# A change to a kernel

A Trainium2 kernel in raw Bass. Each change is traced through the code before it is run; then its result is given, and at the end why.

## The inputs

From the reference program:

~~~python
kernel_name = 'mk_perceiver_d1_seqx_r8_1e314c'
~~~

The reference program's inputs, by name, type and shape:

~~~text
x: float32 [1, 128, 512]
ctx_4096: float32 [1, 2048, 512]
L0_xattn_Wq: float32 [512, 512]
L0_xattn_Wk: float32 [512, 128]
L0_xattn_Wv: float32 [512, 128]
L0_xattn_Wo: float32 [512, 512]
L0_attn_in_proj_w: float32 [18560, 512]
L0_attn_conv_w: float32 [10240, 1, 4]
L0_attn_conv_b: float32 [10240]
L0_attn_dt_bias: float32 [128]
L0_attn_D: float32 [128]
L0_attn_norm_w: float32 [8192]
L0_attn_out_proj_w: float32 [512, 8192]
L0_ffn_W_gate: float32 [512, 8]
L0_ffn_b_gate: float32 [8]
L0_ffn_W_e: float32 [8, 512, 512]
L0_ffn_b_e: float32 [8, 512]
~~~

## The kernel

This version passes the check below. Parts that the changes do not touch are left out, as marked.

~~~python
from contextlib import ExitStack
import concourse.bass as bass
from concourse import mybir
F32 = mybir.dt.float32
BF16 = mybir.dt.bfloat16
F32R = mybir.dt.float32r
ALU = mybir.AluOpType
ACT = mybir.ActivationFunctionType
AX = mybir.AxisListType
P = 128
DM = 512
KC = DM // P
SK = 2048
HD = 16
KVH = 8
REP = 4
NKB = SK // P
KCOLS, QCOLS = SK, REP * P
SLOTS = 3
PAIRS = [(0, 0), (0, 1), (0, 2), (1, 0), (1, 1), (2, 0)]
KROWS = HD * len(PAIRS)
MROWS = 2
WARM = 9
KQ_LOADS = 12 * 16
KQ_EARLY = 12 * 16
KQ_REST = 6 * 16
SCALE = float(HD) ** -0.5
QN = 2
SBANKS = (4, 5, 7)
def score_bank(s, b):
    return SBANKS[(b + 2 * s) % 3]
NG = 8
GH = 16
GB = 8
HB = GB // 2
TAPS = 4
PADW = P + TAPS - 1
GROUP = GB * P
NPAR = 8
DT_MIN, DT_MAX = 0.001, 100.0
CPARTS = 3
NE = 8
EPS = 1e-5
C_ID, C_TRI, C_A, C_COMB, C_LT, C_END = 0, 128, 256, 384, 416, 480
def build(nc, d):
    ctx = ExitStack()
    with ctx:
        def sb(name, shape, dt=F32):
            return ctx.enter_context(nc.sbuf_tensor(name, shape, dt))
        def sem(name):
            return ctx.enter_context(nc.semaphore(name))
        res = sb("res", [P, DM])
        xn = sb("xn", [P, DM])
        xT = sb("xT", [P, KC, P])
# ... lines 55 to 65 left out
        dA = sb("dA", [P, P])
        csl = sb("csl", [P, P], BF16)
        csr = sb("csr", [P, GH * P], BF16)
        sqs = sb("sqs", [P, P])
        small = sb("small", [P, 160])
        wx = sb("wx", [P, GB, KC, P])
        wg = sb("wg", [P, GB, KC, P])
        ps = ctx.enter_context(nc.psum_tensor("ps", [P, 8, 512], F32))
        ident = cst[:, C_ID:C_ID + P]
        tri = cst[:, C_TRI:C_TRI + P]
        acoef = cst[:, C_A:C_A + P]
        comb = cst[:, C_COMB:C_COMB + 32]
        lower = cst[:, C_LT:C_LT + NE * NE].rearrange("p (e j) -> p e j", e=NE)
# ... lines 79 to 92 left out
        rank = small[:, 72:80]
        wsel = small[:, 80:88]
        B = sb("arena_b", [P, 12288])
        with ExitStack() as early:
            wo = early.enter_context(nc.sbuf_tensor("wo", [P, GB * DM], F32))
            bc = early.enter_context(nc.sbuf_tensor("bc", [P, 2048], F32))
            A = early.enter_context(nc.sbuf_tensor("arena_a", [P, 20480], F32))
        wo_l = sb("wo_low", [P, GB, DM], F32R)
        yw_h = sb("yw_high", [P, GB, P], F32R)
        yw_l = sb("yw_low", [P, GB, P], F32R)
        wo_h = sb("wo_high", [P, GB, DM], F32R)
        we = sb("we", [P, NE, KC, DM])
        wc_v = wo[:, :].rearrange("p (b k f) -> p b k f", b=GB, k=KC)
        wo_v = wo[:, :].rearrange("p (b n) -> p b n", b=GB)
        def carve(arena, sizes):
            at, out = 0, []
            for n in sizes:
                out.append(arena[:, at:at + n])
                at += n
            assert at <= arena.shape[1], (at, arena.shape)
            return out
# ... lines 114 to 155 left out
        ld_par, ld_wdt, ld_wx, ld_wg, ld_wo, ld_we, ld_be = map(
            sem, ["ld_par", "ld_wdt", "ld_wx", "ld_wg", "ld_wo", "ld_we", "ld_be"])
# ... lines 158 to 163 left out
        ln_step, rstd_ready, xt_psum, xt_copied = map(sem, ["ln_step", "rstd_ready", "xt_psum", "xt_copied"])
# ... lines 165 to 176 left out
        xtok_psum, xdt_ready, xd_ready, gate_psum, sg_done, y_psum, u_done, yg_ready = map(
            sem, ["xtok_psum", "xdt_ready", "xd_ready", "gate_psum", "sg_done", "y_psum", "u_done", "yg_ready"])
        sq_done, sqs_ready, ss_psum, gvar_ready, grstd_ready, yw_ready, o_psum, o_added = map(
            sem, ["sq_done", "sqs_ready", "ss_psum", "gvar_ready", "grstd_ready", "yw_ready", "o_psum", "o_added"])
        woh_ready, wol_ready, ywh_ready, ywl_ready = map(sem, ["woh_ready", "wol_ready", "ywh_ready", "ywl_ready"])
        wol3_ready = sem("wol3_ready")
        lg_psum, gate_step, e_psum, t_ready, r_ready, e_added = map(
            sem, ["lg_psum", "gate_step", "e_psum", "t_ready", "r_ready", "e_added"])
        halves = (slice(0, DM // 2), slice(DM // 2, DM))
        chunks = [(slice(512 * n, 512 * n + 512), n) for n in range(4)]
        chunks.insert(QN, (slice(KCOLS, KCOLS + QCOLS), 7))
        block = ctx.enter_context(nc.Block())
        @block.sync
        def _(sp):
# ... lines 191 to 199 left out
            sp.dma_start(wv, d["wv"]).then_inc(ld_wv, 16)
            def stack(i, cols, n, first, count, same, done):
                s = i % SLOTS
                rows = slice(HD * i, HD * i + HD)
                for c in range(count):
                    part = first if same else first + c
                    sp.dma_start(kq[HD * (n + c):HD * (n + c + 1), s, cols],
                                 parts[rows, part, cols]).then_inc(done, 16)
            def stack_q(i, done):
                for n, count in ((0, 3), (3, 2), (5, 1)):
                    stack(i, slice(KCOLS, KCOLS + QCOLS), n, 0, count, same=False, done=done)
            def stack_k(i, done, cols=slice(0, KCOLS)):
                for n, part in ((0, 0), (3, 1), (5, 2)):
                    stack(i, cols, n, part, 3 - part, same=True, done=done)
# ... lines 214 to 247 left out
            def stack_cs(g):
                sp.dma_start(csl[CPARTS:CPARTS + GH * CPARTS, :],
                             d["cs"][bass.ds(g * GH, GH)].rearrange("h c n -> (h c) n")).then_inc(ld_cs, 16)
                sp.dma_start(csr[0:CPARTS, :].rearrange("c (h n) -> c h n", h=GH),
                             d["cs"][bass.ds(g * GH, GH)].rearrange("h c n -> c h n")).then_inc(ld_cs, 16)
# ... lines 253 to 259 left out
            def load_expert(e):
                sp.dma_start(we[:, bass.ds(e, 1)].rearrange("p o k n -> p (o k) n"),
                             d["we"][bass.ds(e, 1)].rearrange("o p k n -> (o p) k n")).then_inc(ld_we, 16)
# ... lines 263 to 293 left out
            def rstd_of(n):
                pool.wait_ge(ln_step, n * 4 + 3)
                pool.tensor_tensor(rstd, vareps, neghalf, ALU.pow).then_inc(rstd_ready, 1)
# ... lines 297 to 302 left out
            def v_slot(i, s):
                pool.tensor_copy(vw[:, s, :, 0:HD],
vall[:, :, i, :]).then_inc(vslot_ready, 1)
# ... lines 306 to 312 left out
            def conv_params(n):
                pool.tensor_copy(cpar[:], par[:, bass.ds(n, 1), :].rearrange("p o (b c) -> p (o b) c", c=NPAR)
                                 ).then_inc(cpar_set, 1)
            pool.wait_ge(ld_par, 48)
            def skip_term(g, first=False):
                pool.wait_ge(silu_done, g * 2 + 6)
                if not first:
                    pool.wait_ge(sqs_ready, g)
                dcol = par[:, bass.ds(g + 2, 1), :].rearrange("p o (b c) -> p (o b) c", c=NPAR)[:, :, 5:6]
                pool.tensor_tensor(xd, xs, dcol.to_broadcast([P, GB, P]), ALU.mult).then_inc(xd_ready, 1)
            def norm_weight(g, first=False):
                if not first:
                    pool.wait_ge(o_psum, g)
                for h in range(2):
                    pool.wait_ge(yg_ready, g * 2 + h + 1)
                    wcol = par[:, bass.ds(g + 2, 1), HB * NPAR * h:HB * NPAR * (h + 1)].rearrange(
                        "p o (b c) -> p (o b) c", c=NPAR)[:, :, 6:7]
                    at = slice(HB * h, HB * h + HB)
                    pool.tensor_tensor(yw[:, at], yg[:, at], wcol.to_broadcast([P, HB, P]),
                                       ALU.mult).then_inc(yw_ready, 1)
            def weights_low(g, q):
                pool.wait_ge(woh_ready, g * 4 + (q + 1))
                pool.tensor_tensor(wo_l[:, 2 * q:2 * q + 2], wo_v[:, 2 * q:2 * q + 2],
                                   wo_h[:, 2 * q:2 * q + 2], ALU.subtract).then_inc(wol_ready, 1)
            def group_rstd(g):
                pool.wait_ge(gvar_ready, g + 1)
                pool.tensor_tensor(grstd, gvar, neghalf, ALU.pow).then_inc(grstd_ready, 1)
            def group(g, first=False, last=False):
                if not first:
                    norm_weight(g - 1, first=isinstance(g, int) and g == 1)
                if not first:
                    weights_low(g - 1, 1)
                    weights_low(g - 1, 2)
                    group_rstd(g - 1)
                skip_term(g, first)
                if not last:
                    if not first:
                        pool.wait_ge(conv_step, g * 24 + 72)
                    conv_params(g + 3)
                weights_low(g, 0)
            group(0, first=True)
            group(1)
            with pool.Fori(2, NG - 1) as g:
                group(g)
            group(NG - 1, last=True)
            norm_weight(NG - 1)
            weights_low(NG - 1, 1)
            weights_low(NG - 1, 2)
            group_rstd(NG - 1)
            rstd_of(2)
        @block.scalar
        def _(act):
            def second_part(n):
                act.wait_ge(residual, n + 1)
                act.activation(parts[:, 1, chunks[n][0]], resid[:, chunks[n][0]], ACT.Copy).then_inc(part2, 1)
            for n in range(5):
                act.wait_ge(qk_psum, n + 1)
                act.activation(parts[:, 0, chunks[n][0]], ps[:, chunks[n][1], :], ACT.Copy).then_inc(part1, 1)
                second_part(n)
            for t in range(4):
                act.wait_ge(v_psum, t + 1)
                act.activation(vall[:, t * 4:t * 4 + 4], ps[:, 4 + t % 2, :].rearrange(
                    "p (b h c) -> p b h c", b=4, h=KVH), ACT.Copy).then_inc(v_copied, 1)
            def take_maxima(i, s):
                act.wait_ge(m_rows, i + 1)
                act.activation(kq[KROWS:KROWS + MROWS, s, KCOLS:],
                               ps[KROWS:KROWS + MROWS, score_bank((s + 2) % SLOTS, NKB), :], ACT.Copy).then_inc(m_copied, 1)
            def save_pv(i):
                act.wait_ge(pv_groups, i * 4 + 4)
                act.activation(pvs[:, bass.ds(i, 1)].rearrange("p o n -> p (o n)"), ps[:, 6, :],
                               ACT.Copy).then_inc(pv_saved, 1)
            def attend(i, s, first=False, last=False):
                for b in range(NKB):
                    if b == 2 and not first:
                        save_pv(i - 1)
                    if b == NKB - 1 and not last:
                        take_maxima(i + 1, (s + 1) % SLOTS)
                    act.wait_ge(scores, i * NKB + b + 1)
                    if not first or b >= 8:
                        act.wait_ge(pv_groups, i * 4 + b // 4 - 1)
                    act.activation(pb[:, b % 8], ps[:, score_bank(s, b), :], ACT.Exp, scale=SCALE).then_inc(probs, 1)
# ... lines 394 to 404 left out
            def take(n, h, banks, cp, free=None):
                act.wait_ge(proj_psum, n * 2 + h + 1)
                if free is not None:
                    act.wait_ge(conv_step, free)
                act.activation(pre[:, HB * h:HB * h + HB, TAPS - 1:],
                               ps[:, banks + h, :].rearrange("p (b n) -> p b n", b=HB),
                               ACT.Copy).then_inc(pre_ready, 1)
                for b in range(HB):
                    act.activation(xs[:, HB * h + b], ps[:, banks + h, P * b:P * b + P], ACT.Identity,
                                   scale=cp[:, HB * h + b, 3:4], bias=cp[:, HB * h + b, 4:5]).then_inc(tap_done, 1)
            def silu(n, h, to):
                act.wait_ge(conv_step, n * 24 + 12 * h + 12)
                act.activation(to[:, HB * h:HB * h + HB], xs[:, HB * h:HB * h + HB],
                               ACT.Silu).then_inc(silu_done, 1)
# ... lines 419 to 423 left out
                    silu(n - 1, h, to)
                    act.wait_ge(silu_done, 2 * n + h - 1)
                    take(n, h, banks, par_v[:, n], free=24 * (n - 1) + 12 * (h + 1))
            def square(g):
                act.wait_ge(yg_ready, g * 2 + 2)
                act.activation(xd, yg, ACT.Square).then_inc(sq_done, 1)
            def weights_high(g):
                act.wait_ge(ld_wo, g * 16 + 32)
                for q in range(4):
                    act.activation(wo_h[:, 2 * q:2 * q + 2], wo_v[:, 2 * q:2 * q + 2],
                                   ACT.Copy).then_inc(woh_ready, 1)
            def operand_high(g):
                for h in range(2):
                    act.wait_ge(yw_ready, g * 2 + h + 1)
                    act.activation(yw_h[:, HB * h:HB * h + HB], yw[:, HB * h:HB * h + HB],
                                   ACT.Copy).then_inc(ywh_ready, 1)
            def clamps(g, cs, first=False):
                if first:
                    act.wait_ge(cs_stored, 16)
                else:
                    act.wait_ge(y_psum, g * 2)
                for c in cs:
                    act.wait_ge(seg_psum, g * 4 + c + 1)
                    act.activation(em[:, c], ps[:, 4 + c % 2, :].rearrange("p (h n) -> p h n", h=4),
                                   ACT.Relu, scale=-1.0).then_inc(clamped, 1)
            def decays(g):
                for c in range(4):
                    act.wait_ge(clamped, g * 4 + c + 1)
                    act.activation(em[:, c], em[:, c], ACT.Exp, scale=-1.0).then_inc(decay_done, 1)
            def group(g, first=False):
                if not first:
                    square(g - 1)
                    operand_high(g - 1)
                    act.wait_ge(cpar_set, g)
                    act.wait_ge(xtok_psum, g * 2)
                    act.wait_ge(xd_ready, g)
                    for h in range(2):
                        take(g + 2, h, 0, cpar, free=g * 24 + (24 + 12 * (h + 1)))
                        clamps(g, (2 * h, 2 * h + 1))
                else:
                    clamps(g, range(4), first=True)
                for h in range(2):
                    silu(g + 2, h, xs)
                decays(g)
                if not first:
                    act.wait_ge(yg_ready, g * 2)
                for h in range(2):
                    act.wait_ge(gate_psum, g * 2 + h + 1)
                    act.activation(sg[:, HB * h:HB * h + HB],
                                   ps[:, 2 + h, :].rearrange("p (b n) -> p b n", b=HB),
                                   ACT.Silu).then_inc(sg_done, 1)
                weights_high(g)
            group(0, first=True)
            with act.Fori(1, NG) as g:
                group(g)
            square(NG - 1)
            operand_high(NG - 1)
            def expert(e, s, first=False, cols=slice(0, DM), h=0):
                act.wait_ge(t_ready, e + h + 1)
                if not first:
                    act.wait_ge(e_added, e - 1)
                act.activation(re_[:, s, cols], te[:, s, cols], ACT.Relu,
                               scale=wsel[:, bass.ds(e, 1)]).then_inc(r_ready, 1)
            act.wait_ge(gate_step, 7)
            for e in (0, 1):
                expert(e, e, first=True)
            with act.Fori(1, NE // 2 - 1) as pair:
                for u in range(2):
                    expert(pair * 2 + u, u)
            expert(NE - 2, 0)
            for h in range(2):
                expert(NE - 1, 1, cols=halves[h], h=h)
        @block.vector
        def _(dve):
            def layer_norm(n):
                dve.bn_stats(stats, res[:]).then_inc(ln_step, 1)
                dve.wait_ge(ln_step, n * 4 + 1)
                dve.bn_aggr(mv2, stats).then_inc(ln_step, 1)
                dve.wait_ge(ln_step, n * 4 + 2)
                dve.tensor_scalar(vareps, small[:, 7:8], EPS, None, ALU.add).then_inc(ln_step, 1)
                dve.wait_ge(rstd_ready, n + 1)
                dve.tensor_scalar(xn[:], res[:], mean, rstd, ALU.subtract, ALU.mult).then_inc(ln_step, 1)
            def take_transposed(n, bank):
                dve.wait_ge(xt_psum, n + 1)
                dve.tensor_copy(xT[:], ps[:, bank, :].rearrange("p (k n) -> p k n", k=KC)).then_inc(xt_copied, 1)
            dve.memset(xT[:, 0:2], 0.0).then_inc(warm_set, 1)
            dve.wait_ge(ld_x, 16)
            layer_norm(0)
# ... lines 512 to 514 left out
            def third_part(n):
                dve.wait_ge(part2, n + 1)
                dve.tensor_tensor(parts[:, 2, chunks[n][0]], resid[:, chunks[n][0]], parts[:, 1, chunks[n][0]],
                                  ALU.subtract).then_inc(part3, 1)
# ... lines 519 to 563 left out
            def step(n):
                dve.wait_ge(dt_step, n)
# ... lines 566 to 587 left out
            def conv(n, h, cp):
                dve.wait_ge(pre_ready, n * 2 + h + 1)
                for k in reversed(range(TAPS - 1)):
                    for j in range(HB):
                        b = HB * h + j
                        if k == TAPS - 2:
                            dve.wait_ge(tap_done, n * 8 + (b + 1))
                        else:
                            dve.wait_ge(conv_step, n * 24 + (12 * h + HB * (TAPS - 3 - k) + j + 1))
                        dve.scalar_tensor_tensor(xs[:, b], pre[:, b, k:k + P], cp[:, b, k:k + 1],
                                                 xs[:, b], ALU.mult, ALU.add).then_inc(conv_step, 1)
            def cs_parts():
                dve.wait_ge(cs_psum, 1)
                dve.tensor_copy(csparts[:, 0], ps[:, 7, P:2 * P]).then_inc(cs_step, 1)
                dve.wait_ge(cs_step, 1)
                dve.tensor_tensor(csres, ps[:, 7, P:2 * P], csparts[:, 0], ALU.subtract).then_inc(cs_step, 1)
                dve.wait_ge(cs_step, 2)
                dve.tensor_copy(csparts[:, 1], csres).then_inc(cs_step, 1)
                dve.wait_ge(cs_step, 3)
                dve.tensor_tensor(csparts[:, 2], csres, csparts[:, 1], ALU.subtract).then_inc(cs_step, 1)
# ... lines 608 to 612 left out
            def masked_cb():
                for h in range(2):
                    dve.wait_ge(cb_psum, h + 1)
                    dve.tensor_tensor(cbm[:, 4 * h:4 * h + 4],
                                      ps[:, 6 + h, :].rearrange("p (g n) -> p g n", g=4),
                                      tri.unsqueeze(1).to_broadcast([P, 4, P]), ALU.mult).then_inc(cb_ready, 1)
            def gated(g, first=False):
                dve.wait_ge(xd_ready, g + 1)
                if not first:
                    dve.wait_ge(sq_done, g)
                    dve.wait_ge(yw_ready, g * 2)
                dve.wait_ge(sg_done, g * 2 + 2)
                for h in range(2):
                    at = slice(HB * h, HB * h + HB)
                    dve.wait_ge(y_psum, g * 2 + h + 1)
                    dve.tensor_tensor(yg[:, at], ps[:, 4 + h, :].rearrange("p (b n) -> p b n", b=HB),
                                      xd[:, at], ALU.add).then_inc(u_done, 1)
                    dve.wait_ge(u_done, g * 2 + h + 1)
                    dve.tensor_tensor(yg[:, at], yg[:, at], sg[:, at], ALU.mult).then_inc(yg_ready, 1)
            def sum_squares(g, first=False):
                dve.wait_ge(sq_done, g + 1)
                if not first:
                    dve.wait_ge(ss_psum, g)
                dve.tensor_reduce(sqs[:], xd.rearrange("p b n -> p n b"), AX.X, ALU.add).then_inc(sqs_ready, 1)
            def operand_low(g):
                for h in range(2):
                    dve.wait_ge(ywh_ready, g * 2 + h + 1)
                    dve.tensor_tensor(yw_l[:, HB * h:HB * h + HB], yw[:, HB * h:HB * h + HB],
                                      yw_h[:, HB * h:HB * h + HB], ALU.subtract).then_inc(ywl_ready, 1)
            def weights_low(g):
                dve.wait_ge(woh_ready, g * 4 + 4)
                dve.tensor_tensor(wo_l[:, 6:8], wo_v[:, 6:8], wo_h[:, 6:8],
                                  ALU.subtract).then_inc(wol3_ready, 1)
            def group_variance(g):
                dve.wait_ge(ss_psum, g + 1)
                dve.tensor_scalar(gvar, ps[:, 7, 0:1], 1.0 / GROUP, EPS, ALU.mult, ALU.add).then_inc(gvar_ready, 1)
            def add_group(g):
                dve.wait_ge(grstd_ready, g + 1)
                dve.wait_ge(o_psum, g + 1)
                dve.scalar_tensor_tensor(res[:], ps[:, 6, :], grstd, res[:], ALU.mult, ALU.add).then_inc(o_added, 1)
            def times_dt(g):
                for h in range(2):
                    dve.wait_ge(xtok_psum, g * 2 + h + 1)
                    dve.tensor_tensor(
                        xdt[:, GB * h:GB * h + GB], ps[:, h, :].rearrange("p (n c) -> p n c", n=8),
                        dt[:, bass.ds(g * GH + GB * h, GB)].unsqueeze(2).to_broadcast([P, GB, 64]),
                        ALU.mult).then_inc(xdt_ready, 1)
            def group(g, first=False, second=False):
                if not first:
                    gated(g - 1, first=second)
                    weights_low(g - 1)
                    sum_squares(g - 1, first=second)
                    operand_low(g - 1)
                if first:
                    conv(2, 0, par_v[:, 2])
                    masked_cb()
                    conv(2, 1, par_v[:, 2])
                    dve.wait_ge(cb_ready, 2)
                else:
                    for h in range(2):
                        conv(g + 2, h, cpar)
                    group_variance(g - 1)
                if first:
                    times_dt(g)
                for c in range(4):
                    dve.wait_ge(decay_done, g * 4 + c + 1)
                    dve.tensor_tensor(em[:, c], em[:, c], cbm[:, bass.ds(g, 1)].to_broadcast([P, 4, P]),
                                      ALU.mult).then_inc(em_ready, 1)
                if not first:
                    add_group(g - 1)
                    times_dt(g)
            group(0, first=True)
            group(1, second=True)
            with dve.Fori(2, NG) as g:
                group(g)
            gated(NG - 1)
            weights_low(NG - 1)
            sum_squares(NG - 1)
            operand_low(NG - 1)
            group_variance(NG - 1)
            add_group(NG - 1)
            dve.wait_ge(o_added, NG)
            layer_norm(2)
            take_transposed(2, 6)
            dve.wait_ge(lg_psum, 1)
            dve.tensor_tensor(lg, ps[:, 7, 0:NE], bgate[:], ALU.add).then_inc(gate_step, 1)
            dve.wait_ge(gate_step, 1)
            lg_j = lg.unsqueeze(1).to_broadcast([P, NE, NE])
            lg_e = lg.unsqueeze(2).to_broadcast([P, NE, NE])
            dve.tensor_tensor(cmp1, lg_j, lg_e, ALU.is_gt).then_inc(gate_step, 1)
            dve.tensor_tensor(cmp2, lg_j, lg_e, ALU.is_equal).then_inc(gate_step, 1)
            dve.wait_ge(gate_step, 3)
            dve.tensor_tensor(cmp2, cmp2, lower, ALU.mult).then_inc(gate_step, 1)
            dve.wait_ge(gate_step, 4)
            dve.tensor_tensor(cmp1, cmp1, cmp2, ALU.add).then_inc(gate_step, 1)
            dve.wait_ge(gate_step, 5)
            dve.tensor_reduce(rank, cmp1, AX.X, ALU.add).then_inc(gate_step, 1)
            dve.wait_ge(gate_step, 6)
            dve.tensor_scalar(wsel, rank, 1.5, 0.5, ALU.is_lt, ALU.mult).then_inc(gate_step, 1)
            def add_bias(e, s, first=False, cols=slice(0, DM), h=0):
                dve.wait_ge(e_psum, e + h + 1)
                if not first:
                    dve.wait_ge(r_ready, e - 1)
                dve.tensor_tensor(te[:, s, cols], ps[:, s + h, cols],
                                  be[:, bass.ds(e, 1), cols].rearrange("p o n -> p (o n)"),
                                  ALU.add).then_inc(t_ready, 1)
            def add_expert(e, s, first=False, cols=slice(0, DM), h=0):
                dve.wait_ge(r_ready, e + h + 1)
                if not first:
                    dve.wait_ge(e_added, e)
                dve.tensor_tensor(res[:, cols], res[:, cols], re_[:, s, cols], ALU.add).then_inc(e_added, 1)
            dve.wait_ge(ld_be, 16)
            add_bias(0, 0, first=True)
            add_bias(1, 1, first=True)
            add_expert(0, 0, first=True)
            with dve.Fori(1, NE // 2 - 1) as pair:
                for u in range(2):
                    add_bias(pair * 2 + u, u)
                    add_expert(pair * 2 + u - 1, 1 - u)
            add_bias(NE - 2, 0)
            add_expert(NE - 3, 1)
            add_bias(NE - 1, 1, cols=halves[0])
            add_expert(NE - 2, 0)
            add_bias(NE - 1, 1, cols=halves[1], h=1)
            for h in range(2):
                add_expert(NE - 1, 1, cols=halves[h], h=h)
        @block.tensor
        def _(pe):
            def keep_warm(n, bank):
                for _ in range(n):
                    pe.matmul(ps[:, bank, :], identb[:], csr[:, 0:512], start=True, stop=True)
            def transpose_xn(n, src, bank):
                for k in range(KC):
                    last = pe.transpose(ps[:, bank, P * k:P * k + P], src[:, P * k:P * k + P], ident)
                last.then_inc(xt_psum, 1)
            def project_k(t, ks=range(KC)):
                if t:
                    pe.wait_ge(ld_ctx[t], 16)
                for k in ks:
                    if t == 0 and k % 2 == 0:
                        pe.wait_ge(ld_ctx0[k // 2], 16)
                    last = pe.matmul(ps[:, t, :], wk[:, k], ctxT[:, t, k], start=k == 0, stop=k == KC - 1)
                if ks[-1] == KC - 1:
                    last.then_inc(qk_psum, 1)
# ... lines 757 to 776 left out
            def project_v(t, b):
                if b == 0 and t >= 2:
                    pe.wait_ge(v_copied, t - 1)
                for k in range(KC):
                    last = pe.matmul(ps[:, 4 + t % 2, P * b:P * b + P], ctxT[:, t, k, P * b:P * b + P],
                                     wv[:, k], start=k == 0, stop=k == KC - 1)
                if b == 3:
                    last.then_inc(v_psum, 1)
            def rows(i, s, c, first=False):
                if not first:
                    pe.wait_ge(row_maxed, i * 8 + c - 1)
                r, half = c % REP, c // REP
                for j in range(2):
                    at = 1024 * half + 512 * j
                    last = pe.matmul(ps[:, 2 * (c % 2) + j, :], kq[0:KROWS, s, KCOLS + P * r:KCOLS + P * r + P],
                                     kq[0:KROWS, s, at:at + 512], start=True, stop=True)
                last.then_inc(row_scores, 1)
            def maxima_to_rows(i, s):
                pe.wait_ge(m_step, i * 3 + 3)
                bank = score_bank(s, NKB)
                for r in range(REP):
                    last = pe.matmul(ps[KROWS:KROWS + MROWS, bank, P * r:P * r + P], mparts[:, r], identb[:],
                                     start=True, stop=True, tile_position=(0, KROWS))
                last.then_inc(m_rows, 1)
            def columns(i, s, b, first=False):
                if b == 0:
                    pe.wait_ge(m_copied, i + 1)
                if b == 2:
                    pass
                elif not (first and b < 3):
                    pe.wait_ge(probs, i * NKB + (b - 2 if b > 2 else b - 1))
                pe.matmul(ps[:, score_bank(s, b), :], kq[0:KROWS + MROWS, s, P * b:P * b + P],
                          kq[0:KROWS + MROWS, s, KCOLS:], start=True, stop=True).then_inc(scores, 1)
            def product(i, s, grp):
                pe.wait_ge(probs, i * NKB + 4 * grp + 4)
                if grp == 0:
                    pe.wait_ge(vslot_ready, i + 1)
                for j in range(4):
                    last = pe.matmul(ps[32 * j:32 * j + 32, 6, :], vw[:, s, 4 * grp + j], pb[:, (4 * grp + j) % 8],
                                     start=grp == 0, stop=grp == 3, tile_position=(0, 32 * j))
                last.then_inc(pv_groups, 1)
# ... lines 818 to 872 left out
            def combine(f, js):
                pe.wait_ge(pv_saved, 4 * f + js[-1] + 1)
                for j in js:
                    last = pe.matmul(ps[32 * j:32 * j + 32, (0, 3)[f], :], comb, pvs[:, 4 * f + j],
                                     start=True, stop=True, tile_position=(0, 32 * j))
                if js[-1] == 3:
                    last.then_inc(combined, 1)
            def by_token(f):
                pe.wait_ge(comb_copied, f + 1)
                if f:
                    pe.wait_ge(onorm, 2)
                for r in range(REP):
                    last = pe.transpose(ps[:, 2, P * r:P * r + P], csb[:, f, P * r:P * r + P], ident)
                last.then_inc(otr, 1)
            def by_feature(f):
                pe.wait_ge(onorm, 2 * f + 2)
                for k in (2 * f, 2 * f + 1):
                    last = pe.transpose(ps[:, 0, P * k:P * k + P], otok[:, P * k:P * k + P], ident)
                last.then_inc(ot_psum, 1)
            def project_attention(f):
                pe.wait_ge(ot_copied, f + 1)
                for k in (2 * f, 2 * f + 1):
                    last = pe.matmul(ps[:, 1, :], xT[:, k], woa[:, k], start=k == 0, stop=k == KC - 1)
                if f:
                    last.then_inc(attn_psum, 1)
# ... lines 898 to 918 left out
            keep_warm(4, 5)
            pe.wait_ge(xt_copied, 2)
            pe.wait_ge(ld_wdt, 32)
            for k in range(KC):
                last = pe.matmul(ps[:, 7, 0:P], xT[:, k], wdt[:, k], start=k == 0, stop=k == KC - 1)
            last.then_inc(dt_psum, 1)
            def project(w, banks, done, halves=(0, 1)):
                for b in range(HB * halves[0], HB * halves[-1] + HB):
                    for k in range(KC):
                        last = pe.matmul(ps[:, banks + b // HB, P * (b % HB):P * (b % HB) + P],
                                         w[:, b, k], xT[:, k], start=k == 0, stop=k == KC - 1)
                    if b % HB == HB - 1:
                        last.then_inc(done, 1)
            pe.wait_ge(ld_wg, 16)
            project(wg, 0, proj_psum)
            pe.wait_ge(dt_step, 10)
            pe.matmul(ps[:, 7, P:2 * P], dA[:], tri, start=True, stop=True).then_inc(cs_psum, 1)
            pe.wait_ge(ld_wo, 16)
            project(wc_v, 2, proj_psum)
            def out_proj(g, first=False, between=None):
                pe.wait_ge(woh_ready, g * 4 + 4)
                if not first:
                    pe.wait_ge(o_added, g)
                for n in range(3):
                    if n == 1 and between is not None:
                        segments(between, (2, 3))
                    if n == 1:
                        pe.wait_ge(sqs_ready, g + 1)
                        pe.matmul(ps[:, 7, 0:1], sqs[:], ones1, start=True, stop=True).then_inc(ss_psum, 1)
                    for b in range(GB):
                        if n < 2 and b % HB == 0:
                            pe.wait_ge((ywh_ready, ywl_ready)[n], g * 2 + b // HB + 1)
                        if n == 2 and b == 6:
                            pe.wait_ge(wol3_ready, g + 1)
                        elif n == 2 and b % 2 == 0:
                            pe.wait_ge(wol_ready, g * 3 + b // 2 + 1)
                        last = pe.matmul(ps[:, 6, :], (yw_l if n == 1 else yw_h)[:, b],
                                         (wo_l if n == 2 else wo_h)[:, b],
                                         start=n == 0 and b == 0, stop=n == 2 and b == GB - 1)
                last.then_inc(o_psum, 1)
            def segments(g, cs):
                for c in cs:
                    if c >= 2:
                        pe.wait_ge(clamped, g * 4 + c - 1)
                    pe.matmul(ps[:, 4 + c % 2, :], csl[:], csr[:, 512 * c:512 * c + 512],
                              start=True, stop=True).then_inc(seg_psum, 1)
            def gates(g, first=False, halves=(0, 1)):
                pe.wait_ge(ld_wg, g * 16 + 32)
                if first:
                    pe.wait_ge(tap_done, 16)
                else:
                    pe.wait_ge(sg_done, g * 2)
                project(wg, 2, gate_psum, halves)
            def group(g, first=False, second=False):
                pe.wait_ge(ld_wx, g * 16 + 16)
                if first:
                    pe.wait_ge(tap_done, 8)
                else:
                    pe.wait_ge(xdt_ready, g * 2)
                project(wx, 0, proj_psum)
                if first:
                    pe.wait_ge(ld_cs, 32)
                    segments(g, (0, 1))
                    pe.wait_ge(silu_done, 4)
                    for n in range(NG):
                        last = pe.matmul(ps[:, 6 + n // 4, P * (n % 4):P * (n % 4) + P], bt[:, n], ct[:, n],
                                         start=True, stop=True)
                        if n % 4 == 3:
                            last.then_inc(cb_psum, 1)
                    segments(g, (2, 3))
                    gates(g, first=True, halves=(0,))
                else:
                    pe.wait_ge(u_done, g * 2)
                    pe.wait_ge(ld_cs, g * 32 + 32)
                    segments(g, (0, 1))
                    out_proj(g - 1, first=second, between=g)
                for h in range(2):
                    pe.wait_ge(silu_done, g * 2 + h + 5)
                    for b in range(HB):
                        last = pe.transpose(ps[:, h, P * b:P * b + P], xs[:, HB * h + b], ident)
                    last.then_inc(xtok_psum, 1)
                    if not first:
                        gates(g, halves=(h,))
                if first:
                    gates(g, first=True, halves=(1,))
                pe.wait_ge(em_ready, g * 4 + 4)
                pe.wait_ge(xdt_ready, g * 2 + 2)
                for b in range(GB):
                    for o in range(2):
                        h = 2 * b + o
                        last = pe.matmul(ps[64 * o:64 * o + 64, 4 + b // HB, P * (b % HB):P * (b % HB) + P],
                                         xdt[:, h], em[:, h // 4, h % 4], start=True, stop=True,
                                         tile_position=(0, 64 * o))
                    if b % HB == HB - 1:
                        last.then_inc(y_psum, 1)
            group(0, first=True)
            group(1, second=True)
            with pe.Fori(2, NG) as g:
                group(g)
            out_proj(NG - 1)
            keep_warm(14, 2)
            pe.wait_ge(ln_step, 12)
            transpose_xn(2, xn, 6)
            keep_warm(4, 2)
            pe.wait_ge(xt_copied, 3)
            for k in range(KC):
                last = pe.matmul(ps[:, 7, 0:NE], xT[:, k], wgate[:, k], start=k == 0, stop=k == KC - 1)
            last.then_inc(lg_psum, 1)
            pe.wait_ge(ld_we, 16 * NE)
            def expert(e, bank, first=False, cols=slice(0, DM)):
                if not first:
                    pe.wait_ge(t_ready, e - 1)
                for k in range(KC):
                    last = pe.matmul(ps[:, bank, cols], xT[:, k],
                                     we[:, bass.ds(e, 1), k, cols].rearrange("p o n -> p (o n)"),
                                     start=k == 0, stop=k == KC - 1)
                last.then_inc(e_psum, 1)
            for e in (0, 1):
                expert(e, e, first=True)
            with pe.Fori(1, NE // 2 - 1) as pair:
                for u in range(2):
                    expert(pair * 2 + u, u)
            expert(NE - 2, 0)
            for h in range(2):
                expert(NE - 1, 1 + h, cols=halves[h])
def kernel(x, ctx_4096, L0_xattn_Wq, L0_xattn_Wk, L0_xattn_Wv, L0_xattn_Wo, L0_attn_in_proj_w,
           L0_attn_conv_w, L0_attn_conv_b, L0_attn_dt_bias, L0_attn_D, L0_attn_norm_w,
           L0_attn_out_proj_w, L0_ffn_W_gate, L0_ffn_b_gate, L0_ffn_W_e, L0_ffn_b_e):
    import numpy as np
    from ml_dtypes import bfloat16 as bf16
    import concourse.bacc as bacc
# ... lines 1050 to 1053 left out
    def by_partition(w):
        return w.reshape(KC, P, w.shape[-1]).transpose(1, 0, 2)
# ... lines 1056 to 1078 left out
    def blocks(rows):
        return rows.reshape(-1, GB, P, KC, P).transpose(0, 4, 1, 3, 2)
# ... lines 1081 to 1085 left out
    cols = np.zeros((P, NG + 2, GB, NPAR), f)
    order = list(range(NG, NG + 2)) + list(range(NG))
    cols[..., 0:TAPS] = np.asarray(L0_attn_conv_w).reshape(NG + 2, GB, P, TAPS).transpose(2, 0, 1, 3)[:, order]
    cols[..., 4] = np.asarray(L0_attn_conv_b).reshape(NG + 2, GB, P).transpose(2, 0, 1)[:, order]
# ... lines 1090 to 1099 left out
    for name, v in a.items():
        v = np.ascontiguousarray(v)
        arrays[f"in_{name}"] = v
        d[name] = nc.dram_tensor(f"in_{name}", v.shape, mybir.dt.from_np(v.dtype), kind="ExternalInput").ap()
    d["cs"] = nc.dram_tensor("cs_parts", (P, CPARTS, P), BF16).ap()
    d["out"] = nc.dram_tensor("out", (1, P, DM), F32, kind="ExternalOutput").ap().rearrange("a b c -> (a b) c")
# ... lines 1106 to 1109 left out
~~~

## The check

Each version is built for the chip and then run in the instruction-level simulator with its race detector on. The run must end, and the outputs must be finite and agree with the reference within bounds. A version can fail by a data race, a semaphore race, a deadlock, NaN or inf, wrong values, a read of memory that it has not written, or a refusal by the build. The simulator fills memory that was never written with NaN and refuses most reads of bytes that still belong to an earlier tile. The race detector takes semaphore waits and drains, with what follows from them, as order. Queue order serves between TensorE's matmuls and transposes, except in the row-tile case below; on another engine it does not order a compute instruction's write after an earlier compute instruction's read, whatever the distance. It also counts as data races, when nothing orders them, two engines on one PSUM bank and 32-partition quadrant, reads included; two matmuls from different row tiles of one tiling mode into one bank and quadrant; and two Pool instructions in which different Q7 cores both read or both write the same 16 partitions, the cores being counted from each operand's start partition. A wait on an engine's compute instruction covers its earlier compute instructions. Most reads of SBUF or PSUM bytes last written under another tensor's name are refused, padding included.

## Change 1, to the kernel above

~~~diff
--- before.py
+++ after.py
@@ -69,7 +69,6 @@
         sqs = sb("sqs", [P, P])
         small = sb("small", [P, 160])
         wx = sb("wx", [P, GB, KC, P])
-        wg = sb("wg", [P, GB, KC, P])
         ps = ctx.enter_context(nc.psum_tensor("ps", [P, 8, 512], F32))
         ident = cst[:, C_ID:C_ID + P]
         tri = cst[:, C_TRI:C_TRI + P]
@@ -96,12 +95,17 @@
         with ExitStack() as early:
             wo = early.enter_context(nc.sbuf_tensor("wo", [P, GB * DM], F32))
             bc = early.enter_context(nc.sbuf_tensor("bc", [P, 2048], F32))
+            wg = early.enter_context(nc.sbuf_tensor("wg", [P, GB, KC, P], F32))
             A = early.enter_context(nc.sbuf_tensor("arena_a", [P, 20480], F32))
         wo_l = sb("wo_low", [P, GB, DM], F32R)
         yw_h = sb("yw_high", [P, GB, P], F32R)
         yw_l = sb("yw_low", [P, GB, P], F32R)
+        we_h = sb("we_high", [P, 2, KC, DM], F32R)
         wo_h = sb("wo_high", [P, GB, DM], F32R)
-        we = sb("we", [P, NE, KC, DM])
+        with ExitStack() as early:
+            we = early.enter_context(nc.sbuf_tensor("we", [P, NE, KC, DM], F32))
+        we_l = sb("we_low", [P, NE, KC, DM], F32R)
+        x_h, x_l = yw_h[:, 0:KC], yw_l[:, 0:KC]
         wc_v = wo[:, :].rearrange("p (b k f) -> p b k f", b=GB, k=KC)
         wo_v = wo[:, :].rearrange("p (b n) -> p b n", b=GB)
         def carve(arena, sizes):
@@ -180,6 +184,7 @@
             sem, ["sq_done", "sqs_ready", "ss_psum", "gvar_ready", "grstd_ready", "yw_ready", "o_psum", "o_added"])
         woh_ready, wol_ready, ywh_ready, ywl_ready = map(sem, ["woh_ready", "wol_ready", "ywh_ready", "ywl_ready"])
         wol3_ready = sem("wol3_ready")
+        weh_ready, wel_pool, wel_dve, x_parts = map(sem, ["weh_ready", "wel_pool", "wel_dve", "x_parts"])
         lg_psum, gate_step, e_psum, t_ready, r_ready, e_added = map(
             sem, ["lg_psum", "gate_step", "e_psum", "t_ready", "r_ready", "e_added"])
         halves = (slice(0, DM // 2), slice(DM // 2, DM))
@@ -349,17 +354,28 @@
                     if not first:
                         pool.wait_ge(conv_step, g * 24 + 72)
                     conv_params(g + 3)
-                weights_low(g, 0)
+                if not last:
+                    weights_low(g, 0)
             group(0, first=True)
             group(1)
             with pool.Fori(2, NG - 1) as g:
                 group(g)
             group(NG - 1, last=True)
             norm_weight(NG - 1)
-            weights_low(NG - 1, 1)
-            weights_low(NG - 1, 2)
+            for q in range(2):
+                weights_low(NG - 1, q)
             group_rstd(NG - 1)
             rstd_of(2)
+            def expert_low(e, s):
+                pool.wait_ge(weh_ready, e * 2 + 1)
+                pool.tensor_tensor(we_l[:, bass.ds(e, 1), 0:2].rearrange("p o k n -> p (o k) n"),
+                                   we[:, bass.ds(e, 1), 0:2].rearrange("p o k n -> p (o k) n"),
+                                   we_h[:, s, 0:2], ALU.subtract).then_inc(wel_pool, 1)
+            for e in (0, 1):
+                expert_low(e, e)
+            with pool.Fori(1, NE // 2) as pair:
+                for u in range(2):
+                    expert_low(pair * 2 + u, u)
         @block.scalar
         def _(act):
             def second_part(n):
@@ -427,9 +443,9 @@
             def square(g):
                 act.wait_ge(yg_ready, g * 2 + 2)
                 act.activation(xd, yg, ACT.Square).then_inc(sq_done, 1)
-            def weights_high(g):
+            def weights_high(g, qs):
                 act.wait_ge(ld_wo, g * 16 + 32)
-                for q in range(4):
+                for q in qs:
                     act.activation(wo_h[:, 2 * q:2 * q + 2], wo_v[:, 2 * q:2 * q + 2],
                                    ACT.Copy).then_inc(woh_ready, 1)
             def operand_high(g):
@@ -452,8 +468,8 @@
                     act.activation(em[:, c], em[:, c], ACT.Exp, scale=-1.0).then_inc(decay_done, 1)
             def group(g, first=False):
                 if not first:
+                    operand_high(g - 1)
                     square(g - 1)
-                    operand_high(g - 1)
                     act.wait_ge(cpar_set, g)
                     act.wait_ge(xtok_psum, g * 2)
                     act.wait_ge(xd_ready, g)
@@ -472,23 +488,42 @@
                     act.activation(sg[:, HB * h:HB * h + HB],
                                    ps[:, 2 + h, :].rearrange("p (b n) -> p b n", b=HB),
                                    ACT.Silu).then_inc(sg_done, 1)
-                weights_high(g)
+                    if h == 0:
+                        weights_high(g, (0,))
+                weights_high(g, (1, 2, 3))
             group(0, first=True)
             with act.Fori(1, NG) as g:
                 group(g)
+            operand_high(NG - 1)
             square(NG - 1)
-            operand_high(NG - 1)
+            def expert_high(e, s, first=False):
+                if not first:
+                    act.wait_ge(e_psum, e - 1)
+                for h in range(2):
+                    act.activation(we_h[:, s, 2 * h:2 * h + 2],
+                                   we[:, bass.ds(e, 1), 2 * h:2 * h + 2].rearrange("p o k n -> p (o k) n"),
+                                   ACT.Copy).then_inc(weh_ready, 1)
+            act.wait_ge(ld_we, 16 * NE)
+            act.wait_ge(gate_psum, 2 * NG)
+            for e in (0, 1):
+                expert_high(e, e, first=True)
+            act.wait_ge(o_psum, NG)
+            act.wait_ge(xt_psum, 3)
+            act.activation(x_h, ps[:, 6, :].rearrange("p (k n) -> p k n", k=KC), ACT.Copy).then_inc(x_parts, 1)
             def expert(e, s, first=False, cols=slice(0, DM), h=0):
                 act.wait_ge(t_ready, e + h + 1)
                 if not first:
                     act.wait_ge(e_added, e - 1)
                 act.activation(re_[:, s, cols], te[:, s, cols], ACT.Relu,
                                scale=wsel[:, bass.ds(e, 1)]).then_inc(r_ready, 1)
-            act.wait_ge(gate_step, 7)
             for e in (0, 1):
+                expert_high(e + 2, e)
+                if e == 0:
+                    act.wait_ge(gate_step, 7)
                 expert(e, e, first=True)
             with act.Fori(1, NE // 2 - 1) as pair:
                 for u in range(2):
+                    expert_high(pair * 2 + (u + 2), u)
                     expert(pair * 2 + u, u)
             expert(NE - 2, 0)
             for h in range(2):
@@ -639,10 +674,10 @@
                     dve.wait_ge(ywh_ready, g * 2 + h + 1)
                     dve.tensor_tensor(yw_l[:, HB * h:HB * h + HB], yw[:, HB * h:HB * h + HB],
                                       yw_h[:, HB * h:HB * h + HB], ALU.subtract).then_inc(ywl_ready, 1)
-            def weights_low(g):
+            def weights_low(g, q):
                 dve.wait_ge(woh_ready, g * 4 + 4)
-                dve.tensor_tensor(wo_l[:, 6:8], wo_v[:, 6:8], wo_h[:, 6:8],
-                                  ALU.subtract).then_inc(wol3_ready, 1)
+                at = slice(2 * q, 2 * q + 2)
+                dve.tensor_tensor(wo_l[:, at], wo_v[:, at], wo_h[:, at], ALU.subtract).then_inc(wol3_ready, 1)
             def group_variance(g):
                 dve.wait_ge(ss_psum, g + 1)
                 dve.tensor_scalar(gvar, ps[:, 7, 0:1], 1.0 / GROUP, EPS, ALU.mult, ALU.add).then_inc(gvar_ready, 1)
@@ -660,7 +695,7 @@
             def group(g, first=False, second=False):
                 if not first:
                     gated(g - 1, first=second)
-                    weights_low(g - 1)
+                    weights_low(g - 1, 3)
                     sum_squares(g - 1, first=second)
                     operand_low(g - 1)
                 if first:
@@ -686,14 +721,25 @@
             with dve.Fori(2, NG) as g:
                 group(g)
             gated(NG - 1)
-            weights_low(NG - 1)
+            weights_low(NG - 1, 3)
+            operand_low(NG - 1)
             sum_squares(NG - 1)
-            operand_low(NG - 1)
+            weights_low(NG - 1, 2)
+            def expert_low(e, s):
+                dve.wait_ge(weh_ready, e * 2 + 2)
+                dve.tensor_tensor(we_l[:, bass.ds(e, 1), 2:4].rearrange("p o k n -> p (o k) n"),
+                                  we[:, bass.ds(e, 1), 2:4].rearrange("p o k n -> p (o k) n"),
+                                  we_h[:, s, 2:4], ALU.subtract).then_inc(wel_dve, 1)
             group_variance(NG - 1)
+            expert_low(0, 0)
             add_group(NG - 1)
             dve.wait_ge(o_added, NG)
             layer_norm(2)
+            expert_low(1, 1)
+            dve.wait_ge(x_parts, 1)
             take_transposed(2, 6)
+            dve.wait_ge(xt_copied, 3)
+            dve.tensor_tensor(x_l, xT[:], x_h, ALU.subtract).then_inc(x_parts, 1)
             dve.wait_ge(lg_psum, 1)
             dve.tensor_tensor(lg, ps[:, 7, 0:NE], bgate[:], ALU.add).then_inc(gate_step, 1)
             dve.wait_ge(gate_step, 1)
@@ -723,11 +769,14 @@
                 dve.tensor_tensor(res[:, cols], res[:, cols], re_[:, s, cols], ALU.add).then_inc(e_added, 1)
             dve.wait_ge(ld_be, 16)
             add_bias(0, 0, first=True)
+            expert_low(2, 0)
             add_bias(1, 1, first=True)
+            expert_low(3, 1)
             add_expert(0, 0, first=True)
             with dve.Fori(1, NE // 2 - 1) as pair:
                 for u in range(2):
                     add_bias(pair * 2 + u, u)
+                    expert_low(pair * 2 + (u + 2), u)
                     add_expert(pair * 2 + u - 1, 1 - u)
             add_bias(NE - 2, 0)
             add_expert(NE - 3, 1)
@@ -935,21 +984,24 @@
             pe.matmul(ps[:, 7, P:2 * P], dA[:], tri, start=True, stop=True).then_inc(cs_psum, 1)
             pe.wait_ge(ld_wo, 16)
             project(wc_v, 2, proj_psum)
-            def out_proj(g, first=False, between=None):
-                pe.wait_ge(woh_ready, g * 4 + 4)
+            def out_proj(g, first=False, between=None, last_group=False):
                 if not first:
                     pe.wait_ge(o_added, g)
                 for n in range(3):
                     if n == 1 and between is not None:
                         segments(between, (2, 3))
-                    if n == 1:
+                    if n == (2 if last_group else 1):
                         pe.wait_ge(sqs_ready, g + 1)
                         pe.matmul(ps[:, 7, 0:1], sqs[:], ones1, start=True, stop=True).then_inc(ss_psum, 1)
                     for b in range(GB):
                         if n < 2 and b % HB == 0:
                             pe.wait_ge((ywh_ready, ywl_ready)[n], g * 2 + b // HB + 1)
+                        if n == 0 and b % 2 == 0:
+                            pe.wait_ge(woh_ready, g * 4 + b // 2 + 1)
                         if n == 2 and b == 6:
                             pe.wait_ge(wol3_ready, g + 1)
+                        elif n == 2 and b == 4 and last_group:
+                            pe.wait_ge(wol3_ready, g + 2)
                         elif n == 2 and b % 2 == 0:
                             pe.wait_ge(wol_ready, g * 3 + b // 2 + 1)
                         last = pe.matmul(ps[:, 6, :], (yw_l if n == 1 else yw_h)[:, b],
@@ -1015,32 +1067,38 @@
             group(1, second=True)
             with pe.Fori(2, NG) as g:
                 group(g)
-            out_proj(NG - 1)
+            out_proj(NG - 1, last_group=True)
             keep_warm(14, 2)
             pe.wait_ge(ln_step, 12)
             transpose_xn(2, xn, 6)
             keep_warm(4, 2)
+            def expert(e, bank, s, first=False, cols=slice(0, DM)):
+                if not first:
+                    pe.wait_ge(t_ready, e - 1)
+                for n in range(3):
+                    for k in range(KC):
+                        if n == 0 and k % 2 == 0:
+                            pe.wait_ge(weh_ready, e * 2 + (k // 2 + 1))
+                        if n == 2 and k % 2 == 0:
+                            pe.wait_ge((wel_pool, wel_dve)[k // 2], e + 1)
+                        w = we_l[:, bass.ds(e, 1), k, cols].rearrange("p o n -> p (o n)") if n == 2 else we_h[:, s, k, cols]
+                        if first and e == 0 and k == 0 and n < 2:
+                            pe.wait_ge(x_parts, n + 1)
+                        last = pe.matmul(ps[:, bank, cols], (x_l if n == 1 else x_h)[:, k], w,
+                                         start=n == 0 and k == 0, stop=n == 2 and k == KC - 1)
+                last.then_inc(e_psum, 1)
+            expert(0, 0, 0, first=True)
             pe.wait_ge(xt_copied, 3)
             for k in range(KC):
                 last = pe.matmul(ps[:, 7, 0:NE], xT[:, k], wgate[:, k], start=k == 0, stop=k == KC - 1)
             last.then_inc(lg_psum, 1)
-            pe.wait_ge(ld_we, 16 * NE)
-            def expert(e, bank, first=False, cols=slice(0, DM)):
-                if not first:
-                    pe.wait_ge(t_ready, e - 1)
-                for k in range(KC):
-                    last = pe.matmul(ps[:, bank, cols], xT[:, k],
-                                     we[:, bass.ds(e, 1), k, cols].rearrange("p o n -> p (o n)"),
-                                     start=k == 0, stop=k == KC - 1)
-                last.then_inc(e_psum, 1)
-            for e in (0, 1):
-                expert(e, e, first=True)
+            expert(1, 1, 1, first=True)
             with pe.Fori(1, NE // 2 - 1) as pair:
                 for u in range(2):
-                    expert(pair * 2 + u, u)
-            expert(NE - 2, 0)
+                    expert(pair * 2 + u, u, u)
+            expert(NE - 2, 0, 0)
             for h in range(2):
-                expert(NE - 1, 1 + h, cols=halves[h])
+                expert(NE - 1, 1 + h, 1, cols=halves[h])
 def kernel(x, ctx_4096, L0_xattn_Wq, L0_xattn_Wk, L0_xattn_Wv, L0_xattn_Wo, L0_attn_in_proj_w,
            L0_attn_conv_w, L0_attn_conv_b, L0_attn_dt_bias, L0_attn_D, L0_attn_norm_w,
            L0_attn_out_proj_w, L0_ffn_W_gate, L0_ffn_b_gate, L0_ffn_W_e, L0_ffn_b_e):
~~~

### Trace

1. Hunks in order.
- Allocation: `wg` moves into the `early` stack between `bc` and `A`. `we_h` [P,2,4,512] F32R is new. `we` gets its own freed stack, with `we_l` after it. `x_h`, `x_l` are views of `yw_h`, `yw_l`.
- Semaphores: `weh_ready`, `wel_pool`, `wel_dve`, `x_parts`.
- Pool: the last group's low weights become q=0,1 after `norm_weight`; `expert_low` is added for k 0:2.
- Scalar: `operand_high` comes before `square`; `weights_high` is split; `expert_high` and the `x_h` copy from bank 6 are added.
- Vector: `weights_low(g, q)`; a tail order with q=2; `expert_low` for k 2:4; `x_l`.
- Tensor: finer `woh_ready` waits; the last `ss_psum` matmul moves to n=2; experts become three F32R passes into banks 0, 1 and 2.

2. Layout in bytes per partition, from the `early` base. Before release: `wo` 0–16384, `bc` –24576, `wg` –40960, `A` –122880. After: `wo_l` 0–16384, `yw_h` –20480, `yw_l` –24576, `we_h` –40960, `wo_h` –57344, `we` –122880, and `we_l` on exactly the bytes of `we`. The top is unchanged: 16384 left the plain allocations and entered this stack. `wo_h` and `we` keep their offsets inside `A`. Only `we_h` over `wg` and `we_l` over `we` are new overlays.

3. Does `we_h` overwrite a live `wg`? The last readers are `gates(7)`, whose two halves bring `gate_psum` to 16. The scalar engine runs `act.wait_ge(gate_psum, 2 * NG)` before `expert_high(0, 0)`. PE waited on `ld_wg` for 7*16+32 before reading, so the last load is ordered too. Closed.

4. Is `we_l` over `we` read under the wrong name? `expert_low` subtracts element for element in place, on one expert's half. Scalar reads `we[e]` 0:2, then raises `weh_ready` to 2e+1, and Pool waits `e * 2 + 1`. The 2:4 half reaches 2e+2, and Vector waits `e * 2 + 2`. No byte of `we` is read after its `we_l` write. The DMA is ordered through `act.wait_ge(ld_we, 16 * NE)`. PE reads `we_l` k 0,1 after `wel_pool` e+1 and k 2,3 after `wel_dve` e+1. The halves match the writers.

5. Slot reuse of `we_h`. `expert_high(2, 0)` waits `e_psum` 1, meaning expert 0 is done; e=4 waits 3; e=7 waits 6. PE passes n=2 of expert e-2 only after both low-part semaphores, so both subtractions reading that slot precede the increment. The scalar loop gives 2,3, then 4,5 and 6,7; Pool and Vector also cover 0 to 7. Closed.

6. `x_h` and `x_l`. `yw_h` is last read by `out_proj(7)` and by Vector's `operand_low(7)`, which feeds `ywl_ready` to PE. Scalar waits `o_psum` 8, then `xt_psum` 3, and writes `x_h`. Vector waits `x_parts` 1 before `take_transposed(2, 6)`, so Scalar and Vector never read bank 6 together. `x_l` waits `xt_copied` 3. PE's n=0 waits `x_parts` 1 and n=1 waits 2. Two engines increment `x_parts`, but Vector's increment follows its own wait for 1, so no wait is ambiguous.

7. Last `out_proj`, g=7. Pool's `wol_ready` total is 21 from groups 0–6, then 22 and 23. PE waits 22 at b=0 and 23 at b=2. At b=4 it waits `wol3_ready` 9, at b=6 it waits 8. Vector gives 8 for q=3 and 9 for q=2. PE's n=2 first waits `sqs_ready` 8 and issues `ss_psum`. Vector does `sum_squares` and q=2 before `group_variance`, which waits `ss_psum` 8. No cycle. For a middle group, g=3, n=2 waits 10, 11, 12 and wol3 4, and Pool gives three per group.

8. Does splitting `weights_high` expose `wo_h`? Scalar now copies q=0 after `gate_psum` 2g+1. For g≥1 PE raises that after `out_proj(g-1)`, whose n=2 waited for Pool's and Vector's reads of `wo_h`. For g=0 the bytes lie in `A`, whose carve lines are left out. Since `wo_h` is rewritten every group, only pre-group or group-0 data can be there. The `bt`, `ct` matmuls precede the first gate half on PE, `cs_stored` was waited for, and `silu(2, 1)` needs `conv(2, 1)`, which follows `masked_cb`. No shown group-0-only reader remains.

9. Could the earlier `ld_wo` wait deadlock? It now precedes the second `sg_done` of g. PE's second gate half waits for `sg_done` no further than 2g, and its transposes need earlier silus, so PE gets through. The SP reload lines are left out; the printed lines show no dependence on that second increment.

10. `operand_high` before `square`. It waits `yw_ready` 2g, from `norm_weight(g-1)`, which needs `yg_ready` and `o_psum` g-1 and nothing from this `square`. `gated` rewrites `yg` only after `sq_done`, and `sum_squares` waits `sq_done`. The next `operand_high` is covered because `norm_weight` waits the preceding `o_psum`. Closed.

11. Tail cycle hunt. Vector's `expert_low(0, 0)` stands before `add_group(7)` and needs `weh_ready` 2. Scalar supplies it before its `o_psum` wait, so layer norm proceeds. Pool does `rstd_of(2)` and then `expert_low(0, 0)`; PE expert 0 ends and `lg_psum` follows. Scalar issues `expert_high(2, 0)` on `e_psum` 1 before waiting `gate_step` 7. Vector `add_bias(0)` raises `t_ready` 1, then `expert_low(2, 0)` needs 6, already on its way. `expert_low(3, 1)` needs 8: Scalar does `expert(0)` on `t_ready` 1, then `expert_high(3, 1)` on `e_psum` 2. In the loop, `expert_low(4, 0)` needs 10: Scalar passes `expert(1)` on `t_ready` 2 and has `e_psum` 3. `expert_low(5, 1)` needs 12: Scalar's `expert(2)` wants `t_ready` 3 and `e_added` 1, both given. `expert_low(6, 0)` needs 14: Scalar's `expert(3)` wants `t_ready` 4 and `e_added` 2, and Vector did `add_expert(1)` before. On PE, expert 7's second half reuses waits already met. No cycle.

12. Banks and operands. Expert 0 writes bank 0; `times_dt(7)` was its last reader and PE waited `xdt_ready` 16. Bank 1 is alike. Later experts wait `t_ready` e-1. The last half uses bank 2, used by `keep_warm` only since. Accumulation starts at n=0,k=0 and ends at n=2,k=3; bank 0's group finishes before the gate matmul in bank 7. Each matmul is at most 512 fp32, one bank, as the Trainium skill's PSUM page requires. Pool touches only SBUF, as that page also demands. Both matmul operands are F32R, and high·high, low·high and high·low leave only a low·low residue.

13. Forecast: no failing step emerges. The riskiest new access is `we_h` over `wg`, closed by `act.wait_ge(gate_psum, 2 * NG)`; next is its slot reuse, closed by `act.wait_ge(e_psum, e - 1)`. What stays open is the left-out SP reloads and the carve of `A`. A pass is expected.

Verdict before the run: it passes the check (chance of passing: 86 in 100).

### Result

The version passed the check.

## Why change 1 passed

A near version failed with a data race:

~~~text
PsumBankConflict: PSUM bank conflict (core 0): Activation READ(ps) and the earlier DVE READ(ps) both use PSUM bank 6, partitions 0-31, and nothing orders them: the earlier instruction is DVE instruction #512 and engine Activation is only synchronized with DVE instructions through #510.
Prior Instruction I-1899 : DVE TensorCopy wait:S[xt_psum]>=3 out=[dt.float32@xT_set:[[512, 128], [1, 512]]] in=[dt.float32@ps_set+3072:[[4096, 128], [1, 512]]]  update:S[xt_copied]++1
[cut]
~~~

From that version to this one:

~~~diff
--- before.py
+++ after.py
@@ -737,6 +737,6 @@
             layer_norm(2)
             expert_low(1, 1)
+            dve.wait_ge(x_parts, 1)
             take_transposed(2, 6)
-            dve.wait_ge(x_parts, 1)
             dve.wait_ge(xt_copied, 3)
             dve.tensor_tensor(x_l, xT[:], x_h, ALU.subtract).then_inc(x_parts, 1)
~~~

The most fragile place is PSUM bank 6 in the tail. After `transpose_xn(2, xn, 6)`, the scalar engine reads it (`act.activation(x_h, ps[:, 6, :]...`) and so does the vector engine (`take_transposed(2, 6)`). Both are released by the same `xt_psum` count of 3, which orders each after TensorE but not against the other. In this version `dve.wait_ge(x_parts, 1)` stands before `take_transposed(2, 6)`. Only the `x_h` activation raises `x_parts` to 1, so the vector read follows the scalar read.

In the near version that wait stood after `take_transposed(2, 6)`. It then protected only the subtraction into `x_l`. The message names the pair: Activation READ against I-1899, a DVE TensorCopy from `ps` at offset 3072 (bank 6) into `xT` with only `wait:S[xt_psum]>=3`.

The deciding rule is the checker's: two engines on one bank and quadrant need an order, reads included. The Trainium skill's PSUM page agrees, having measured ScalarE-read with VectorE-read raising the collision. The near version run on a chip: not run.

The two new overlays hold by `act.wait_ge(gate_psum, 2 * NG)` (16) for `we_h` over `wg`, and by the `weh_ready` waits of 2e+1 and 2e+2 for `we_l` over `we`.

The trace in hindsight. The forecast was right. Step 6 decided the sharpest point: it quoted the wait on `x_parts` 1 before `take_transposed(2, 6)` and said the two engines never read bank 6 together, which is what the near version's run tests. The closing step ranked `we_h` over `wg` as riskiest instead.

Recounted: offsets 40960, 57344 and 122880; `wol_ready` 7 + 14 = 21, then 22 and 23; `wol3_ready` 8 and 9; `e_psum` waits 1, 3 and 6; `weh_ready` 6 to 14. 

Steps 8 and 9 rested partly on left-out lines, the carve of `A` and the SP reloads. The passing run settles both for the checker, and step 11's absence of a cycle as well.

To carry over. When a change gives a second engine a read of a PSUM bank and quadrant that another engine already evacuates, check that semaphore waits or drains, with what follows from them, order one read after the other; a shared wait on the TensorE producer does not order the two.
